# A change to a kernel

A Trainium2 kernel in raw Bass. Each change is traced through the code before it is run; then its result is given, and at the end why.

## The inputs

From the reference program:

~~~python
kernel_name = 'mk_dlrm_tower_d1_rec_r8_f54a12'
~~~

The reference program's inputs, by name, type and shape:

~~~text
r_dense_t: float32 [2048, 256]
ids: int32 [2048, 26]
tbl_0: float32 [12500, 64]
tbl_1: float32 [125000, 64]
tbl_2: float32 [1000, 64]
tbl_3: float32 [1250, 64]
tbl_4: float32 [1000, 64]
tbl_5: float32 [1000, 64]
tbl_6: float32 [12500, 64]
tbl_7: float32 [12500, 64]
tbl_8: float32 [12500, 64]
tbl_9: float32 [1000, 64]
tbl_10: float32 [1250, 64]
tbl_11: float32 [1000, 64]
tbl_12: float32 [1000, 64]
tbl_13: float32 [1000, 64]
tbl_14: float32 [1250, 64]
tbl_15: float32 [12500, 64]
tbl_16: float32 [1000, 64]
tbl_17: float32 [12500, 64]
tbl_18: float32 [1250, 64]
tbl_19: float32 [125000, 64]
tbl_20: float32 [125000, 64]
tbl_21: float32 [1250, 64]
tbl_22: float32 [1000, 64]
tbl_23: float32 [1000, 64]
tbl_24: float32 [1250, 64]
tbl_25: float32 [1250, 64]
W_top1: float32 [768, 512]
b_top1: float32 [512]
W_top2: float32 [512, 256]
b_top2: float32 [256]
W_top3: float32 [256, 1]
L0_rec_Wd: float32 [128, 256]
L0_rec_gd: float32 [128]
L0_rec_bd: float32 [128]
L0_rec_Ws: float32 [128, 64]
L0_rec_gs: float32 [128]
L0_rec_bs: float32 [128]
L0_rec_Wsi: float32 [32, 26]
L0_rec_gsi: float32 [32]
L0_rec_bsi: float32 [32]
L0_rec_Wl: float32 [512, 528]
L0_rec_gl: float32 [512]
L0_rec_bl: float32 [512]
~~~

## The kernel

This version passes the check below. Parts that the changes do not touch are left out, as marked.

~~~python
import math
from contextlib import ExitStack
import concourse.bass as bass
from concourse import mybir
FP32 = mybir.dt.float32
INT32 = mybir.dt.int32
ALU = mybir.AluOpType
ACT = mybir.ActivationFunctionType
AXX = mybir.AxisListType.X
P = 128
NF, D = 26, 64
E = 128
NP = 32
DD = 256
MAXD, DIMS = 512, 384
H1, H2 = 512, 256
EPS = 1e-5
NQ = 4
NJ = P // NQ
TPG = 2
GB = TPG * P
GRAM = NP + 2
BATCHES = [range(0, 3), range(3, 6), range(6, 9), range(9, 13)]
PIECES = 8
SW = [NP - 8 * q for q in range(4)]
SB = [8 * sum(SW[:q]) for q in range(4)]
ROW_X = 8 * sum(SW)
ROW_S = ROW_X + NP
ROW_SX = ROW_S + NP
ROW_ONE = ROW_SX + 1
RC = 6
LASTK = ROW_ONE + 1 - 5 * P
def tri(i, j):
    return i * (i - 1) // 2 + j
def after(engine, sem, value):
    if not isinstance(value, int) or value > 0:
        engine.wait_ge(sem, value)
        if not isinstance(value, int) and engine.engine in (mybir.EngineType.Activation, mybir.EngineType.Pool, mybir.EngineType.SP):
            engine.nop(nofuse=True)
def tower(nc, a, out):
    T = a["ids"].shape[0] // P
    G = T // TPG
    LAG = 2
    tables = [a[f"tbl_{f}"] for f in range(NF)]
    with ExitStack() as ctx:
        def sb(name, shape, dt=FP32):
            return ctx.enter_context(nc.sbuf_tensor(name, shape, dt))
        def sem(name):
            return ctx.enter_context(nc.semaphore(name))
        ws = sb("ws", [P, D]); wsi = sb("wsi", [NP, NF]); wd = sb("wd", [P, DD])
        gs = sb("gs", [P, 1]); bs = sb("bs", [P, 1]); gd = sb("gd", [P, 1]); bd = sb("bd", [P, 1])
        gsi = sb("gsi", [P, NP]); bsi = sb("bsi", [P, NP]); gl = sb("gl", [P, 3]); bl = sb("bl", [P, 3])
        w1 = sb("w1", [P, 5, H1]); w2 = sb("w2", [P, 4, H2]); w3 = sb("w3", [P, 2])
        b1 = sb("b1", [P, 4]); b2 = sb("b2", [P, 2])
        ident = sb("ident", [P, P]); center = sb("center", [P, P]); center_p = sb("center_p", [NP, NP])
        ones = sb("ones", [P, P]); mean_e = sb("mean_e", [P, P]); mean_o = sb("mean_o", [P, P])
        wsc = sb("wsc", [P, 2, D])
        wsg = sb("wsg", [P, 2, D])
        gram_w = sb("gram_w", [P, P])
        proj = [sb(f"proj{h}", [P, E]) for h in range(2)]
        mix = sb("mix", [P, NQ * NP])
        bias_y = sb("bias_y", [P, NP])
        wdt = sb("wdt", [P, 2, E])
# ... lines 64 to 81 left out
        V = [sb(f"V{h}", [P, P, GRAM]) for h in range(2)]
        wl = V[0][:, :, :].rearrange("p s c -> p (s c)")[:, 0:4 * 528].rearrange("p (o r) -> p o r", o=4)
        wlr = V[1][:, :, :].rearrange("p s c -> p (s c)")[:, 0:4 * RC * P].rearrange("p (o r) -> p o r", o=4)
        zs = sb("zs", [P, GRAM, TPG, NJ])
        sxr = sb("sxr", [1, NQ, TPG, NJ])
        zt = sb("zt", [P, RC, GB])
        dense = sb("dense", [P, TPG, DD]); dense_l = sb("dense_l", [P, TPG, DD])
        dt = sb("dt", [P, 2, NQ, TPG, NJ]); dtl = sb("dtl", [P, 2, NQ, TPG, NJ])
        sqx = sb("sqx", [P, GB]); sdx = sb("sdx", [P, GB]); rx = sb("rx", [P, GB]); xn = sb("xn", [P, GB]); xt = sb("xt", [P, NQ, TPG, NJ])
        o_sb = sb("o_sb", [P, 4, GB]); sqo = sb("sqo", [P, 4, GB]); sdo = sb("sdo", [P, GB]); ro = sb("ro", [P, GB]); z = sb("z", [P, 3, GB])
        h1 = sb("h1", [P, 4, GB]); h2 = sb("h2", [P, 2, GB]); y_sb = sb("y_sb", [1, NQ, TPG, NJ])
        bank = [ctx.enter_context(nc.psum_tensor(f"bank{i}", [P, 512], FP32)) for i in range(8)]
        b_tr, b_g, b_mix, b_y, b_z, L = bank[0], bank[1], bank[2], bank[3:5], bank[5], bank[6:8]
        by_sample = [nc.dram_tensor(f"by_sample{h}", (NF, P, D), FP32, kind="Internal").ap() for h in range(2)]
        rows = nc.dram_tensor("rows", (ROW_SX + 1, GB), FP32, kind="Internal").ap()
        w_small, w_wl, w_mlp = sem("w_small"), sem("w_wl"), sem("w_mlp")
        ident_ready, consts_ready, const_chain = sem("ident_ready"), sem("consts_ready"), sem("const_chain")
        prep_mm, prep_dve = sem("prep_mm"), sem("prep_dve")
        idx_loaded = [sem(f"idx_loaded{h}") for h in range(2)]
        gathered = [sem(f"gathered{h}") for h in range(2)]
        emb_transposed, embt_copied, gw_done = sem("emb_transposed"), sem("embt_copied"), sem("gw_done")
        prod_done, varn_done, varm_done, stdn_done, rstdn_done, nrm_ready = (
            sem("prod_done"), sem("varn_done"), sem("varm_done"), sem("stdn_done"), sem("rstdn_done"), sem("nrm_ready"))
        nrm_stored = [sem(f"nrm_stored{h}") for h in range(2)]
        byn_loaded = [sem(f"byn_loaded{h}") for h in range(2)]
        mix_done, mixed_copied, proj_done = sem("mix_done"), sem("mixed_copied"), sem("proj_done")
        y_biased, y_squared, vary_done, stdy_done, rstdy_done, y_scaled = (
            sem("y_biased"), sem("y_squared"), sem("vary_done"), sem("stdy_done"), sem("rstdy_done"), sem("y_scaled"))
        x_in_v = sem("x_in_v")
        gram_done, zs_copied, rows_stored, rows_loaded = sem("gram_done"), sem("zs_copied"), sem("rows_stored"), sem("rows_loaded")
        dense_loaded, densel_loaded = sem("dense_loaded"), sem("densel_loaded")
        x_transposed, dt_copied, x_projected, x_squared, x_var, x_std, x_step, x_ready = (
            sem("x_transposed"), sem("dt_copied"), sem("x_projected"), sem("x_squared"), sem("x_var"), sem("x_std"), sem("x_step"), sem("x_ready"))
        o_done, o_copied, o_squared, o_var, o_std, o_rstd, z_ready = (
            sem("o_done"), sem("o_copied"), sem("o_squared"), sem("o_var"), sem("o_std"), sem("o_rstd"), sem("z_ready"))
        l_transposed, dtl_copied, h1_done, h1_relued, h2_done, h2_relued, y_done, y_copied, out_stored = (
            sem("l_transposed"), sem("dtl_copied"), sem("h1_done"), sem("h1_relued"), sem("h2_done"), sem("h2_relued"),
            sem("y_done"), sem("y_copied"), sem("out_stored"))
        N_SMALL, N_MLP, W_WL = 10, 7, 1
        PREP = {}
        ids_v = a["ids"].rearrange("(t p) f -> p t f", p=P)
        dense_v = a["r_dense_t"].rearrange("(t p) f -> p t f", p=P)
        out_v = out.rearrange("(g t q j) d -> g q t (j d)", g=G, t=TPG, q=NQ)
        def column(x):
            return x.rearrange("(p o) -> p o", o=1)
        def iterations(engine, body, end=G):
            for i in range(LAG):
                body(i)
            with engine.Fori(LAG, end) as i:
                body(i)
            for i in range(end, G + LAG):
                body(i)
        def stages(i):
            if not isinstance(i, int):
                return [(True, True, True)] * TPG, True, True
            live = [tuple(0 <= TPG * i + s - back < T for back in range(3)) for s in range(TPG)]
            return live, i < G, i >= LAG
        def lagging(i, s, k, lag):
            back = 1 if k >= lag else 2
            tile = TPG * i + s - back
            if isinstance(tile, int) and not 0 <= tile < T:
                return None
            return tile, (k - lag) % PIECES, (s - back) % 2
        block = ctx.enter_context(nc.Block())
        @block.sync
        def _(sp):
            def load(dst, src, s, slow=False):
                sp.dma_start(dst, src, allow_slow_non_contiguous=slow).then_inc(s, 16)
            for h in range(2):
                load(idx[h][:, :], ids_v[:, h, :], idx_loaded[h])
            load(ws[:, :], a["L0_rec_Ws"], w_small)
            load(gs[:, :], column(a["L0_rec_gs"]), w_small)
            load(bs[:, :], column(a["L0_rec_bs"]), w_small)
            load(wsi[:, :], a["L0_rec_Wsi"], w_small)
            load(wd[:, :], a["L0_rec_Wd"], w_small)
            load(gd[:, :], column(a["L0_rec_gd"]), w_small)
            load(bd[:, :], column(a["L0_rec_bd"]), w_small)
            load(gsi[:, :], a["L0_rec_gsi"].rearrange("(o p) -> o p", o=1).broadcast_to([P, NP]), w_small)
            load(bsi[:, :], a["L0_rec_bsi"].rearrange("(o p) -> o p", o=1).broadcast_to([P, NP]), w_small)
            load(b2[:, :], a["b_top2"].rearrange("(c p) -> p c", p=P), w_small, True)
            load(wl[:, :, :], a["L0_rec_Wl"].rearrange("(c p) r -> p c r", p=P), w_wl)
            load(gl[:, :], a["L0_rec_gl"][0:DIMS].rearrange("(c p) -> p c", p=P), w_mlp, True)
            load(bl[:, :], a["L0_rec_bl"][0:DIMS].rearrange("(c p) -> p c", p=P), w_mlp, True)
            load(b1[:, :], a["b_top1"].rearrange("(c p) -> p c", p=P), w_mlp, True)
            load(w3[:, :], a["W_top3"].rearrange("(c p) o -> p (c o)", p=P), w_mlp, True)
            load(w1[:, 0:3, :], a["W_top1"][0:DIMS, :].rearrange("(c p) m -> p c m", p=P), w_mlp)
            load(w1[:, 3:5, :], a["W_top1"][MAXD:, :].rearrange("(c p) m -> p c m", p=P), w_mlp)
            load(w2[:, :, :], a["W_top2"].rearrange("(c p) m -> p c m", p=P), w_mlp)
            def body(i):
                live, front, back = stages(i)
                if front:
                    after(sp, dt_copied, 2 * i)
                    sp.dma_start(dense[:, :, :], dense_v[:, bass.ds(TPG * i, TPG), :]).then_inc(dense_loaded, 16)
                if back:
                    after(sp, dtl_copied, 2 * (i - LAG))
                    sp.dma_start(dense_l[:, :, :], dense_v[:, bass.ds(TPG * (i - LAG), TPG), :]).then_inc(densel_loaded, 16)
                for s in range(TPG):
                    t = TPG * i + s
                    if live[s][0]:
                        if not isinstance(i, int) or i + 1 < G:
                            after(sp, gathered[s], 16 * NF * (i + 1))
                            sp.dma_start(idx[s][:, :], ids_v[:, bass.ds(t + TPG, 1), :].rearrange("p t f -> p (t f)")).then_inc(idx_loaded[s], 16)
                        after(sp, nrm_ready, t + 1)
                        sp.dma_start(by_sample[s].rearrange("n l d -> l n d"), nrm[s][:, :, :]).then_inc(nrm_stored[s], 16)
                        after(sp, nrm_stored[s], 16 * (i + 1))
                        after(sp, mix_done, 4 * (t - 1))
                        for q in range(NQ):
                            sp.dma_start(byn[s][32 * q:32 * q + NF, :, :],
                                         by_sample[s][:, NJ * q:NJ * (q + 1), :]).then_inc(byn_loaded[s], 16)
                    if s == 1 and live[s][2]:
                        g = i - 1
                        after(sp, zs_copied, 5 * TPG * (g + 1))
                        after(sp, rows_loaded, 32 * g)
                        for q in range(NQ):
                            cols = rows[:, 2 * NJ * q:2 * NJ * (q + 1)]
                            for k in range(4):
                                dst = cols[SB[k]:SB[k] + 8 * SW[k], :].rearrange("(i p) c -> p i c", i=8)
                                sp.dma_start(dst, zs[32 * q + 8 * k:32 * q + 32, 8 * k:8 * k + 8, :, :]
                                             .rearrange("p i t j -> p i (t j)")).then_inc(rows_stored, 16)
                            dst = cols[ROW_X:ROW_X + 2 * NP, :].rearrange("(i p) c -> p i c", i=2)
                            sp.dma_start(dst, zs[32 * q:32 * q + 32, NP:NP + 2, :, :].rearrange("p i t j -> p i (t j)")
                                         ).then_inc(rows_stored, 16)
                        sp.dma_start(rows[ROW_SX:ROW_SX + 1, :], sxr[:, :, :, :].rearrange("p q t j -> p (q t j)")
                                     ).then_inc(rows_stored, 16)
                        after(sp, rows_stored, 16 * 21 * (g + 1))
                        after(sp, o_done, 2 * g)
                        sp.dma_start(zt[:, 0:5, :], rows[0:5 * P, :].rearrange("(c k) b -> k c b", k=P)).then_inc(rows_loaded, 16)
                        sp.dma_start(zt[0:ROW_SX + 1 - 5 * P, 5, :], rows[5 * P:ROW_SX + 1, :]).then_inc(rows_loaded, 16)
                if back:
                    after(sp, y_copied, i - LAG + 1)
                    g = i - LAG
                    sp.dma_start(out_v[bass.ds(g, 1), :, :, :], y_sb[:, :, :, :]).then_inc(out_stored, 16)
            iterations(sp, body, G - 1)
            sp.wait_ge(out_stored, 16 * G)
        @block.gpsimd
        def _(pool):
            nc.gpsimd.memset(ident[:, :], 0.0).then_inc(ident_ready, 1)
            pool.wait_ge(ident_ready, 1)
            nc.gpsimd.affine_select(out=ident[:, :], in_=ident[:, :], compare_op=ALU.not_equal, fill=1.0, base=0,
                                    pattern=[[-1, P]], channel_multiplier=1).then_inc(ident_ready, 1)
            def body(i):
                for s in range(TPG):
                    t = TPG * i + s
                    after(pool, nrm_ready, t - 1)
                    after(pool, idx_loaded[s], 16 * (i + 1))
                    for f in range(NF):
                        pool.indirect_dma_start(out=emb[s][:, f, :], out_offset=None, in_=tables[f],
                                                in_offset=bass.IndirectOffsetOnAxis(ap=idx[s][:, f:f + 1], axis=0)
                                                ).then_inc(gathered[s], 16)
            for i in range(2):
                body(i)
            with pool.Fori(2, G) as i:
                body(i)
        @block.tensor
        def _(pe):
            pe.wait_ge(w_small, 16 * N_SMALL)
            pe.wait_ge(consts_ready, 1)
            nc.tensor.matmul(bank[0][:, 0:D], center[:, :], ws[:, :], start=True, stop=True).then_inc(prep_mm, 1)
            nc.tensor.matmul(bank[1][0:NF, 0:NP], wsi[:, :], center_p[:, :], start=True, stop=True).then_inc(prep_mm, 1)
            for c in range(2):
                last = nc.tensor.matmul(bank[2][:, c * E:(c + 1) * E], wd[:, c * P:(c + 1) * P], center[:, :], start=True, stop=True)
            last.then_inc(prep_mm, 1)
            pe.wait_ge(prep_dve, 1)
            nc.tensor.matmul(bank[3][:, 0:P], wsc[:, :, :].rearrange("p a d -> p (a d)"),
                             wsc[:, :, :].rearrange("p a d -> p (a d)"), start=True, stop=True).then_inc(prep_mm, 1)
            nc.tensor.transpose(bank[4][:, 0:E], wsg[:, :, :].rearrange("p a d -> p (a d)"), ident[:, :]).then_inc(prep_mm, 1)
            pe.wait_ge(prep_dve, 2)
            nc.tensor.matmul(bank[5][:, 0:NP], ones[0:NF, :], mix[0:NF, 0:NP], start=True, stop=True).then_inc(prep_mm, 1)
            pe.wait_ge(w_mlp, 16 * N_MLP)
            for m in range(4):
                for c in range(3):
                    last = nc.tensor.matmul(bank[6][:, m:m + 1], w1[:, c, m * P:(m + 1) * P], bl[:, c:c + 1],
                                            start=(c == 0), stop=(c == 2))
            last.then_inc(prep_mm, 1)
            pe.wait_ge(prep_dve, 3)
            for c in range(RC):
                if c >= 2:
                    pe.wait_ge(prep_dve, 4 + c - 2 + 1)
                else:
                    pe.wait_ge(prep_dve, 4)
                for oc in range(4):
                    last = nc.tensor.transpose(bank[6 + c % 2][:, oc * P:(oc + 1) * P], wlr[:, oc, c * P:(c + 1) * P], ident[:, :])
                last.then_inc(prep_mm, 1)
            pe.wait_ge(prep_dve, 4 + RC)
            def slot(i, s, live):
                t = TPG * i + s
                tb, tc = t - 1, t - 2
                sb_, sc = (s + 1) % 2, s
                A, B, C = live
                for k in range(PIECES):
                    if B and k % 2 == 0:
                        g = k // 2
                        if k == 0:
# ... lines 275 to 318 left out
                    yield k
            def body(i):
                live, front, back = stages(i)
                g = i - LAG
                for s in range(TPG):
                    for k in slot(i, s, live[s]):
# ... lines 325 to 340 left out
                        if front and p == 2:
                            after(pe, x_squared, i + 1)
                            nc.tensor.matmul(L[0][:, 0:GB], mean_e[:, :], sqx[:, :], start=True, stop=True).then_inc(x_var, 1)
                        if back and 4 <= p < 8:
                            oc = p - 4
# ... lines 346 to 370 left out
                        for m in {11: (0, 1), 12: (2, 3)}.get(p, ()) if back else ():
# ... lines 372 to 378 left out
                            if m % 2:
                                last.then_inc(h1_done, 1)
                        if back and p == 14:
                            after(pe, h1_relued, 4 * (g + 1))
                            for m in range(2):
                                for c in range(4):
                                    last = nc.tensor.matmul(L[1][:, m * GB:(m + 1) * GB], w2[:, c, m * P:(m + 1) * P], h1[:, c, :],
                                                            start=(c == 0), stop=(c == 3))
                            last.then_inc(h2_done, 1)
                        if back and p == 15:
                            after(pe, h2_relued, 2 * (g + 1))
                            for c in range(2):
                                last = nc.tensor.matmul(L[0][0:1, 0:GB], w3[:, c:c + 1], h2[:, c, :], start=(c == 0), stop=(c == 1))
                            last.then_inc(y_done, 1)
            iterations(pe, body)
        @block.scalar
        def _(act):
            act.wait_ge(prep_dve, 4 + RC)
            def slot(i, s, live):
                t = TPG * i + s
                tb, tc = t - 1, t - 2
                A, B, C = live
                for k in range(PIECES):
                    if B and k % 2 == 0:
                        g = k // 2
                        after(act, mix_done, 4 * tb + g + 1)
                        after(act, proj_done, 8 * tb + 2 * g - 2)
                        nc.scalar.activation(mixed[g % 2][:, :], b_mix[:, :], ACT.Copy).then_inc(mixed_copied, 1)
                    if A and k < 4:
                        c0, c1 = BATCHES[k][0], BATCHES[k][-1] + 1
                        after(act, emb_transposed, 4 * t + k + 1)
                        after(act, gw_done, 4 * t + k - 3)
                        nc.scalar.activation(embt[:, c0:c1, :], b_tr[:, 0:(c1 - c0) * P].rearrange("p (c l) -> p c l", l=P),
                                             ACT.Copy).then_inc(embt_copied, 1)
                    if C and k % 2:
                        r = k // 2
                        after(act, gram_done, 4 * tc + r + 1)
                        if r == 0:
                            after(act, rows_stored, 16 * 21 * (i - 1))
                        nc.scalar.activation(zs[:, :, s, 8 * r:8 * r + 8].rearrange("p c j -> p j c"),
                                             b_z[:, 0:8 * GRAM].rearrange("p (j c) -> p j c", c=GRAM), ACT.Copy).then_inc(zs_copied, 1)
                        if r == 3:
                            nc.scalar.activation(sxr[:, :, s, :], b_z[0:1, 8 * GRAM:8 * GRAM + P].rearrange("p (q j) -> p q j", q=NQ),
                                                 ACT.Copy).then_inc(zs_copied, 1)
                    at = lagging(i, s, k, 1)
                    if at:
                        u, n, _ = at
                        after(act, y_biased, 8 * u + n + 1)
                        after(act, vary_done, 8 * u + n - 1)
                        nc.scalar.activation(sq[n % 2][:, :, :], yb[n % 4][:, :, :], ACT.Square, scale=NP ** -0.5
                                             ).then_inc(y_squared, 1)
                    at = lagging(i, s, k, 2)
                    if at:
                        u, n, _ = at
                        after(act, vary_done, 8 * u + n + 1)
                        after(act, rstdy_done, 8 * u + n - 1)
                        nc.scalar.activation(std_y[n % 2][:, :], var_y[n % 2][:, :], ACT.Sqrt, bias=eps[:, 0:1]).then_inc(stdy_done, 1)
                    if A and k == 4:
                        after(act, varm_done, t + 1)
                        after(act, rstdn_done, t)
                        nc.scalar.activation(std_n[:, :], var_m[:, :], ACT.Sqrt, bias=eps[:, 0:1]).then_inc(stdn_done, 1)
                    yield k
            def body(i):
                live, front, back = stages(i)
                g = i - LAG
                for s in range(TPG):
                    for k in slot(i, s, live[s]):
                        p = PIECES * s + k
                        if front and p == 1:
                            after(act, x_transposed, i + 1)
                            after(act, x_projected, i)
                            for tt in range(TPG):
                                nc.scalar.activation(dt[:, :, :, tt, :], L[0][:, 2 * tt * P:2 * (tt + 1) * P]
                                                     .rearrange("p (f q j) -> p f q j", f=2, q=NQ), ACT.Copy).then_inc(dt_copied, 1)
                        if front and p == 2:
                            after(act, x_projected, i + 1)
                            after(act, x_var, i)
                            nc.scalar.activation(sqx[:, :], L[1][:, 0:GB], ACT.Square).then_inc(x_squared, 1)
                        if front and p == 3:
                            after(act, x_var, i + 1)
                            after(act, x_step, 2 * i)
                            nc.scalar.activation(sdx[:, :], L[0][:, 0:GB], ACT.Sqrt, bias=eps[:, 0:1]).then_inc(x_std, 1)
                        if back and p in (6, 8):
                            h = (p - 6) // 2
                            after(act, o_done, 2 * g + h + 1)
                            after(act, z_ready, g)
                            after(act, o_var, g)
                            nc.scalar.activation(o_sb[:, 2 * h:2 * h + 2, :], L[h][:, :].rearrange("p (c b) -> p c b", c=2), ACT.Copy
                                                 ).then_inc(o_copied, 1)
                            nc.scalar.activation(sqo[:, 2 * h:2 * h + 2, :], L[h][:, :].rearrange("p (c b) -> p c b", c=2), ACT.Square
                                                 ).then_inc(o_squared, 1)
                        if back and p == 10:
                            after(act, o_var, g + 1)
                            after(act, o_rstd, g)
                            nc.scalar.activation(sdo[:, :], L[0][:, 0:GB], ACT.Sqrt, bias=eps[:, 0:1]).then_inc(o_std, 1)
                            after(act, l_transposed, g + 1)
                            after(act, h1_done, 2 * g)
                            for tt in range(TPG):
                                nc.scalar.activation(dtl[:, :, :, tt, :], L[1][:, 2 * tt * P:2 * (tt + 1) * P]
                                                     .rearrange("p (f q j) -> p f q j", f=2, q=NQ), ACT.Copy).then_inc(dtl_copied, 1)
                        if back and p in (12, 13):
                            h = p - 12
                            after(act, h1_done, 2 * g + h + 1)
                            after(act, h2_done, g)
                            for m in (2 * h, 2 * h + 1):
                                nc.scalar.activation(h1[:, m, :], L[1 - h][:, (m % 2) * GB:(m % 2 + 1) * GB], ACT.Relu,
                                                     bias=b1p[:, m:m + 1]).then_inc(h1_relued, 1)
                        if back and p == 15:
                            after(act, h2_done, g + 1)
                            after(act, y_done, g)
                            for m in range(2):
                                nc.scalar.activation(h2[:, m, :], L[1][:, m * GB:(m + 1) * GB], ACT.Relu,
                                                     bias=b2[:, m:m + 1]).then_inc(h2_relued, 1)
                        if back and p == 15:
                            after(act, y_done, g + 1)
                            after(act, out_stored, 16 * g)
                            nc.scalar.activation(y_sb[:, :, :, :].rearrange("p q t j -> p (q t j)"), L[0][0:1, 0:GB], ACT.Copy
                                                 ).then_inc(y_copied, 1)
            iterations(act, body)
        @block.vector
        def _(dve):
            chain = [0]
            def link(ins):
                chain[0] += 1
                ins.then_inc(const_chain, 1)
                dve.wait_ge(const_chain, chain[0])
            nc.vector.memset(eps[:, :], EPS)
            nc.vector.memset(ones[:, :], 1.0)
            nc.vector.memset(mean_e[:, :], 1.0 / E)
            nc.vector.memset(mean_o[:, :], 1.0 / MAXD)
            for x in (proj[0], proj[1], gram_w, mix):
                nc.vector.memset(x[:, :], 0.0)
            for h in range(2):
                nc.vector.memset(byn[h][:, :, :], 0.0)
            nc.vector.memset(zt[64:96, RC - 1, :], 1.0)
            link(nc.vector.memset(wlr[:, :, :], 0.0))
            dve.wait_ge(ident_ready, 2)
            nc.vector.tensor_scalar(center[:, :], ident[:, :], -1.0 / E, None, ALU.add)
            nc.vector.tensor_scalar(center_p[:, :], ident[0:NP, 0:NP], -1.0 / NP, None, ALU.add).then_inc(consts_ready, 1)
            dve.wait_ge(w_small, 16 * N_SMALL)
            dve.wait_ge(prep_mm, 1)
            for h in range(2):
                nc.vector.tensor_copy(wsc[:, h, :], bank[0][:, 0:D])
                last = nc.vector.tensor_scalar(wsg[:, h, :], bank[0][:, 0:D], gs[:, 0:1], None, ALU.mult)
            last.then_inc(prep_dve, 1)
            dve.wait_ge(prep_mm, 2)
            for q in range(NQ):
                last = nc.vector.tensor_copy(mix[32 * q:32 * q + NF, NP * q:NP * (q + 1)], bank[1][0:NF, 0:NP])
            last.then_inc(prep_dve, 1)
            dve.wait_ge(prep_mm, 3)
            nc.vector.tensor_copy(wdt[:, :, :], bank[2][:, 0:2 * E].rearrange("p (c e) -> p c e", c=2))
            dve.wait_ge(prep_mm, 5)
            for h in range(2):
                r = slice(64 * h, 64 * h + 64)
                nc.vector.tensor_scalar(gram_w[r, r], bank[3][r, r], 1.0 / E, None, ALU.mult)
                nc.vector.tensor_copy(proj[h][r, :], bank[4][r, 0:E])
            dve.wait_ge(prep_mm, 6)
            nc.vector.tensor_scalar(bias_y[:, :], bank[5][:, 0:NP], bs[:, 0:1], None, ALU.mult)
            dve.wait_ge(w_wl, 16 * W_WL)
            for p in range(NP):
                for k in range((p + 7) // 8):
                    n = min(8, p - 8 * k)
                    at = SB[k] + p - 8 * k
                    src = tri(p + 1, 8 * k + 1)
                    nc.vector.tensor_copy(wlr[:, :, at:at + SW[k] * (n - 1) + 1:SW[k]], wl[:, :, src:src + n])
                last = nc.vector.tensor_copy(wlr[:, :, ROW_X + p:ROW_X + p + 1], wl[:, :, tri(p + 1, 0):tri(p + 1, 0) + 1])
            link(last)
            def strip(k):
                return wlr[:, :, SB[k]:SB[k] + 8 * SW[k]].rearrange("o c (i p) -> o c i p", i=8)
            def over(x, k, axis):
                v = x[:, 8 * k:8 * k + 8].unsqueeze(2) if axis == 0 else x[:, 8 * k:NP].unsqueeze(1)
                return v.unsqueeze(1).broadcast_to([P, 4, 8, SW[k]])
            for k in range(4):
                tmp = wtmp[:, :, :, 0:SW[k]]
                link(nc.vector.tensor_tensor(tmp, strip(k), over(bsi, k, 1), ALU.mult))
                link(nc.vector.tensor_reduce(u2[:, :, 8 * k:8 * k + 8], tmp, AXX, ALU.add))
            link(nc.vector.tensor_tensor(wtmp[:, :, 0, :], u2[:, :, :], bsi[:, :].unsqueeze(1).broadcast_to([P, 4, NP]), ALU.mult))
            link(nc.vector.tensor_reduce(wlr[:, :, ROW_ONE:ROW_ONE + 1], wtmp[:, :, 0, :], AXX, ALU.add))
            link(nc.vector.tensor_scalar(wlr[:, :, ROW_ONE:ROW_ONE + 1], wlr[:, :, ROW_ONE:ROW_ONE + 1], float(E), None, ALU.mult))
            for k in range(4):
                tmp = wtmp[:, :, :, 0:SW[k]]
                link(nc.vector.tensor_tensor(tmp, strip(k), over(bsi, k, 0), ALU.mult))
                link(nc.vector.tensor_reduce(u1[:, :, 8 * k:NP] if k == 0 else wtmp2[:, :, 0:SW[k]], tmp.rearrange("o c i p -> o c p i"), AXX, ALU.add))
                if k:
                    link(nc.vector.tensor_tensor(u1[:, :, 8 * k:NP], u1[:, :, 8 * k:NP], wtmp2[:, :, 0:SW[k]], ALU.add))
            link(nc.vector.tensor_tensor(u1[:, :, :], u1[:, :, :], u2[:, :, :], ALU.add))
            gp = gsi[:, :].unsqueeze(1).broadcast_to([P, 4, NP])
            link(nc.vector.tensor_tensor(wlr[:, :, ROW_S:ROW_S + NP], u1[:, :, :], gp, ALU.mult))
            wx = wlr[:, :, ROW_X:ROW_X + NP]
            link(nc.vector.tensor_tensor(wtmp[:, :, 0, :], wx, bsi[:, :].unsqueeze(1).broadcast_to([P, 4, NP]), ALU.mult))
            link(nc.vector.tensor_reduce(wlr[:, :, ROW_SX:ROW_SX + 1], wtmp[:, :, 0, :], AXX, ALU.add))
            link(nc.vector.tensor_tensor(wx, wx, gp, ALU.mult))
            for k in range(4):
                g = gpq[:, :, 0:SW[k]]
                link(nc.vector.tensor_tensor(g, gsi[:, 8 * k:8 * k + 8].unsqueeze(2).broadcast_to([P, 8, SW[k]]),
                                             gsi[:, 8 * k:NP].unsqueeze(1).broadcast_to([P, 8, SW[k]]), ALU.mult))
                link(nc.vector.tensor_tensor(strip(k), strip(k), g.unsqueeze(1).broadcast_to([P, 4, 8, SW[k]]), ALU.mult))
            nc.vector.tensor_copy(gpq[:, 0, :], gsi[:, :]).then_inc(prep_dve, 1)
            dve.wait_ge(prep_mm, 7)
            dve.wait_ge(w_mlp, 16 * N_MLP)
            nc.vector.tensor_tensor(b1p[:, :], bank[6][:, 0:4], b1[:, :], ALU.add).then_inc(prep_dve, 1)
            for c in range(3):
                nc.vector.tensor_scalar(w1[:, c, :], w1[:, c, :], gl[:, c:c + 1], None, ALU.mult)
            for c in range(RC):
                dve.wait_ge(prep_mm, 8 + c)
                link(nc.vector.tensor_reduce(wmean[:, c:c + 1], bank[6 + c % 2][:, :], AXX, ALU.add))
                link(nc.vector.tensor_scalar(wmean[:, c:c + 1], wmean[:, c:c + 1], -1.0 / MAXD, None, ALU.mult))
                nc.vector.tensor_scalar(wlt[:, c, :], bank[6 + c % 2][:, :], wmean[:, c:c + 1], None, ALU.add).then_inc(prep_dve, 1)
            for h in range(2):
                nc.vector.memset(V[h][:, :, NP + 1:NP + 2], 1.0)
            def variance(tb, k, par):
                after(dve, y_squared, 8 * tb + k + 1)
                after(dve, stdy_done, 8 * tb + k - 1)
                nc.vector.tensor_reduce(var_y[k % 2][:, :], sq[k % 2][:, :, :], AXX, ALU.add).then_inc(vary_done, 1)
            def scale(tb, k, par):
                g, j2 = k // 2, k % 2
                after(dve, stdy_done, 8 * tb + k + 1)
                nc.vector.reciprocal(rstd_y[k % 2][:, :], std_y[k % 2][:, :]).then_inc(rstdy_done, 1)
                after(dve, rstdy_done, 8 * tb + k + 1)
                dst = V[par][:, :, :].rearrange("e (q m h) c -> e m q h c", q=NQ, h=2)[:, 4 * g:4 * g + 4, :, j2, 0:NP]
                nc.vector.tensor_tensor(dst, yb[k % 4][:, :, :].rearrange("e (m q) p -> e m q p", m=4),
                                        rstd_y[k % 2][:, :].rearrange("e (m q) -> e m q", m=4).unsqueeze(3).broadcast_to([P, 4, NQ, NP]),
                                        ALU.mult).then_inc(y_scaled, 1)
            def slot(i, s, live):
                t = TPG * i + s
                tb = t - 1
                A, B, C = live
                for k in range(PIECES):
                    if B:
                        if k == 0:
                            after(dve, gram_done, 4 * (tb - 1))
                            gx = i if s == 1 else i - 1
                            after(dve, x_ready, gx + 1)
                            nc.vector.tensor_copy(V[(s + 1) % 2][:, :, NP].rearrange("e (q j) -> e q j", q=NQ),
                                                  xt[:, :, (s + 1) % 2, :]).then_inc(x_in_v, 1)
                    at = lagging(i, s, k, 1)
                    if at:
                        u, n, _ = at
                        after(dve, proj_done, 8 * u + n + 1)
                        after(dve, y_scaled, 8 * u + n - 3)
                        nc.vector.tensor_tensor(yb[n % 4][:, :, :], b_y[n % 2][:, :].rearrange("e (s p) -> e s p", p=NP),
                                                bias_y[:, :].unsqueeze(1).broadcast_to([P, 16, NP]), ALU.add).then_inc(y_biased, 1)
                    at = lagging(i, s, k, 2)
                    if at:
                        variance(*at)
                    if A and k < 4:
                        c0, c1 = BATCHES[k][0], BATCHES[k][-1] + 1
                        n0, n1 = 2 * c0, 2 * c1
                        after(dve, gw_done, 4 * t + k + 1)
                        after(dve, varn_done, 4 * t + k - 1)
                        nc.vector.tensor_tensor(prod[k % 2][:, 0:n1 - n0, :], b_g[:, 0:(n1 - n0) * D].rearrange("p (n d) -> p n d", d=D),
                                                emb[s][:, n0:n1, :], ALU.mult).then_inc(prod_done, 1)
                        after(dve, prod_done, 4 * t + k + 1)
                        nc.vector.tensor_reduce(var_n[:, n0:n1], prod[k % 2][:, 0:n1 - n0, :], AXX, ALU.add).then_inc(varn_done, 1)
                    if A and k == 4:
                        after(dve, varn_done, 4 * t + 4)
                        nc.vector.tensor_scalar(var_m[:, :], var_n[:, :], 0.0, None, ALU.max).then_inc(varm_done, 1)
                    if A and k == 5:
                        after(dve, stdn_done, t + 1)
                        nc.vector.reciprocal(rstd_n[:, :], std_n[:, :]).then_inc(rstdn_done, 1)
                        after(dve, rstdn_done, t + 1)
                        after(dve, nrm_stored[s], 16 * i)
                        nc.vector.tensor_tensor(nrm[s][:, :, :], emb[s][:, :, :], rstd_n[:, :].unsqueeze(2).broadcast_to([P, NF, D]),
                                                ALU.mult).then_inc(nrm_ready, 1)
                    at = lagging(i, s, k, 3)
                    if at:
                        scale(*at)
                    yield k
            def body(i):
                live, front, back = stages(i)
                g = i - LAG
                for s in range(TPG):
                    for k in slot(i, s, live[s]):
                        p = PIECES * s + k
                        if front and p == 3:
                            after(dve, x_std, i + 1)
                            nc.vector.reciprocal(rx[:, :], sdx[:, :]).then_inc(x_step, 1)
                            after(dve, x_step, 2 * i + 1)
                            nc.vector.tensor_tensor(xn[:, :], L[1][:, 0:GB], rx[:, :], ALU.mult).then_inc(x_step, 1)
                            after(dve, x_step, 2 * i + 2)
                            after(dve, x_in_v, 2 * i)
                            nc.vector.tensor_scalar(xt[:, :, :, :].rearrange("p q t j -> p (q t j)"), xn[:, :], gd[:, 0:1], bd[:, 0:1],
                                                    ALU.mult, ALU.add).then_inc(x_ready, 1)
                        if back and p == 10:
                            after(dve, o_std, g + 1)
                            nc.vector.reciprocal(ro[:, :], sdo[:, :]).then_inc(o_rstd, 1)
                            after(dve, o_rstd, g + 1)
                            after(dve, o_copied, 2 * (g + 1))
                            after(dve, h1_done, 2 * g)
                            nc.vector.tensor_tensor(z[:, :, :], o_sb[:, 0:3, :], ro[:, :].unsqueeze(1).broadcast_to([P, 3, GB]), ALU.mult
                                                    ).then_inc(z_ready, 1)
            iterations(dve, body)
_NAMES = (["r_dense_t", "ids"] + [f"tbl_{f}" for f in range(NF)] + ["W_top1", "b_top1", "W_top2", "b_top2", "W_top3"]
          + [f"L0_rec_{n}" for n in ("Wd", "gd", "bd", "Ws", "gs", "bs", "Wsi", "gsi", "bsi", "Wl", "gl", "bl")])
def kernel(**inputs):
# ... lines 674 to 678 left out
    for name in _NAMES:
        x = np.ascontiguousarray(inputs[name])
        arrays[f"in_{name}"] = x
        aps[name] = nc.dram_tensor(f"in_{name}", x.shape, mybir.dt.from_np(x.dtype), kind="ExternalInput").ap()
    out = nc.dram_tensor("out_y", (inputs["ids"].shape[0], 1), FP32, kind="ExternalOutput").ap()
# ... lines 684 to 687 left out
~~~

## The check

Each version is built for the chip and then run in the instruction-level simulator with its race detector on. The run must end, and the outputs must be finite and agree with the reference within bounds. A version can fail by a data race, a semaphore race, a deadlock, NaN or inf, wrong values, a read of memory that it has not written, or a refusal by the build. The simulator fills memory that was never written with NaN and refuses most reads of bytes that still belong to an earlier tile. The race detector takes semaphore waits and drains, with what follows from them, as order. Queue order serves between TensorE's matmuls and transposes, except in the row-tile case below; on another engine it does not order a compute instruction's write after an earlier compute instruction's read, whatever the distance. It also counts as data races, when nothing orders them, two engines on one PSUM bank and 32-partition quadrant, reads included; two matmuls from different row tiles of one tiling mode into one bank and quadrant; and two Pool instructions in which different Q7 cores both read or both write the same 16 partitions, the cores being counted from each operand's start partition. A wait on an engine's compute instruction covers its earlier compute instructions. Most reads of SBUF or PSUM bytes last written under another tensor's name are refused, padding included.

## Change 1, to the kernel above

~~~diff
--- before.py
+++ after.py
@@ -96,7 +96,7 @@
         rows = nc.dram_tensor("rows", (ROW_SX + 1, GB), FP32, kind="Internal").ap()
         w_small, w_wl, w_mlp = sem("w_small"), sem("w_wl"), sem("w_mlp")
         ident_ready, consts_ready, const_chain = sem("ident_ready"), sem("consts_ready"), sem("const_chain")
-        prep_mm, prep_dve = sem("prep_mm"), sem("prep_dve")
+        prep_mm, prep_dve, wlr_act = sem("prep_mm"), sem("prep_dve"), sem("wlr_act")
         idx_loaded = [sem(f"idx_loaded{h}") for h in range(2)]
         gathered = [sem(f"gathered{h}") for h in range(2)]
         emb_transposed, embt_copied, gw_done = sem("emb_transposed"), sem("embt_copied"), sem("gw_done")
@@ -117,8 +117,7 @@
         l_transposed, dtl_copied, h1_done, h1_relued, h2_done, h2_relued, y_done, y_copied, out_stored = (
             sem("l_transposed"), sem("dtl_copied"), sem("h1_done"), sem("h1_relued"), sem("h2_done"), sem("h2_relued"),
             sem("y_done"), sem("y_copied"), sem("out_stored"))
-        N_SMALL, N_MLP, W_WL = 10, 7, 1
-        PREP = {}
+        N_SMALL, N_MLP, N_WL = 8, 7, 3
         ids_v = a["ids"].rearrange("(t p) f -> p t f", p=P)
         dense_v = a["r_dense_t"].rearrange("(t p) f -> p t f", p=P)
         out_v = out.rearrange("(g t q j) d -> g q t (j d)", g=G, t=TPG, q=NQ)
@@ -142,6 +141,14 @@
             if isinstance(tile, int) and not 0 <= tile < T:
                 return None
             return tile, (k - lag) % PIECES, (s - back) % 2
+        def wlr_copies(parity):
+            for p in range(parity, NP, 2):
+                for k in range((p + 7) // 8):
+                    n = min(8, p - 8 * k)
+                    at = SB[k] + p - 8 * k
+                    src = tri(p + 1, 8 * k + 1)
+                    yield wlr[:, :, at:at + SW[k] * (n - 1) + 1:SW[k]], wl[:, :, src:src + n]
+                yield wlr[:, :, ROW_X + p:ROW_X + p + 1], wl[:, :, tri(p + 1, 0):tri(p + 1, 0) + 1]
         block = ctx.enter_context(nc.Block())
         @block.sync
         def _(sp):
@@ -156,10 +163,7 @@
             load(wd[:, :], a["L0_rec_Wd"], w_small)
             load(gd[:, :], column(a["L0_rec_gd"]), w_small)
             load(bd[:, :], column(a["L0_rec_bd"]), w_small)
-            load(gsi[:, :], a["L0_rec_gsi"].rearrange("(o p) -> o p", o=1).broadcast_to([P, NP]), w_small)
-            load(bsi[:, :], a["L0_rec_bsi"].rearrange("(o p) -> o p", o=1).broadcast_to([P, NP]), w_small)
             load(b2[:, :], a["b_top2"].rearrange("(c p) -> p c", p=P), w_small, True)
-            load(wl[:, :, :], a["L0_rec_Wl"].rearrange("(c p) r -> p c r", p=P), w_wl)
             load(gl[:, :], a["L0_rec_gl"][0:DIMS].rearrange("(c p) -> p c", p=P), w_mlp, True)
             load(bl[:, :], a["L0_rec_bl"][0:DIMS].rearrange("(c p) -> p c", p=P), w_mlp, True)
             load(b1[:, :], a["b_top1"].rearrange("(c p) -> p c", p=P), w_mlp, True)
@@ -169,14 +173,19 @@
             load(w2[:, :, :], a["W_top2"].rearrange("(c p) m -> p c m", p=P), w_mlp)
             def body(i):
                 live, front, back = stages(i)
-                if front:
-                    after(sp, dt_copied, 2 * i)
-                    sp.dma_start(dense[:, :, :], dense_v[:, bass.ds(TPG * i, TPG), :]).then_inc(dense_loaded, 16)
-                if back:
-                    after(sp, dtl_copied, 2 * (i - LAG))
-                    sp.dma_start(dense_l[:, :, :], dense_v[:, bass.ds(TPG * (i - LAG), TPG), :]).then_inc(densel_loaded, 16)
                 for s in range(TPG):
                     t = TPG * i + s
+                    if s == 1:
+                        if not isinstance(i, int) or i + 1 < G:
+                            after(sp, dt_copied, 2 * (i + 1))
+                            sp.dma_start(dense[:, :, :], dense_v[:, bass.ds(TPG * (i + 1), TPG), :]).then_inc(dense_loaded, 16)
+                        if not isinstance(i, int) or 0 <= i + 1 - LAG < G:
+                            after(sp, dtl_copied, 2 * (i - LAG))
+                            sp.dma_start(dense_l[:, :, :], dense_v[:, bass.ds(TPG * (i + 1 - LAG), TPG), :]).then_inc(densel_loaded, 16)
+                        if not isinstance(i, int) or i > LAG:
+                            g = i - 1 - LAG
+                            after(sp, y_copied, g + 1)
+                            sp.dma_start(out_v[bass.ds(g, 1), :, :, :], y_sb[:, :, :, :]).then_inc(out_stored, 16)
                     if live[s][0]:
                         if not isinstance(i, int) or i + 1 < G:
                             after(sp, gathered[s], 16 * NF * (i + 1))
@@ -207,11 +216,16 @@
                         after(sp, o_done, 2 * g)
                         sp.dma_start(zt[:, 0:5, :], rows[0:5 * P, :].rearrange("(c k) b -> k c b", k=P)).then_inc(rows_loaded, 16)
                         sp.dma_start(zt[0:ROW_SX + 1 - 5 * P, 5, :], rows[5 * P:ROW_SX + 1, :]).then_inc(rows_loaded, 16)
-                if back:
-                    after(sp, y_copied, i - LAG + 1)
-                    g = i - LAG
-                    sp.dma_start(out_v[bass.ds(g, 1), :, :, :], y_sb[:, :, :, :]).then_inc(out_stored, 16)
-            iterations(sp, body, G - 1)
+            sp.dma_start(dense[:, :, :], dense_v[:, 0:TPG, :]).then_inc(dense_loaded, 16)
+            body(0)
+            body(1)
+            body(2)
+            with sp.Fori(3, G - 1) as i:
+                body(i)
+            for i in range(G - 1, G + LAG):
+                body(i)
+            sp.wait_ge(y_copied, G)
+            sp.dma_start(out_v[G - 1:G, :, :, :], y_sb[:, :, :, :]).then_inc(out_stored, 16)
             sp.wait_ge(out_stored, 16 * G)
         @block.gpsimd
         def _(pool):
@@ -241,19 +255,18 @@
             for c in range(2):
                 last = nc.tensor.matmul(bank[2][:, c * E:(c + 1) * E], wd[:, c * P:(c + 1) * P], center[:, :], start=True, stop=True)
             last.then_inc(prep_mm, 1)
-            pe.wait_ge(prep_dve, 1)
-            nc.tensor.matmul(bank[3][:, 0:P], wsc[:, :, :].rearrange("p a d -> p (a d)"),
-                             wsc[:, :, :].rearrange("p a d -> p (a d)"), start=True, stop=True).then_inc(prep_mm, 1)
-            nc.tensor.transpose(bank[4][:, 0:E], wsg[:, :, :].rearrange("p a d -> p (a d)"), ident[:, :]).then_inc(prep_mm, 1)
-            pe.wait_ge(prep_dve, 2)
-            nc.tensor.matmul(bank[5][:, 0:NP], ones[0:NF, :], mix[0:NF, 0:NP], start=True, stop=True).then_inc(prep_mm, 1)
             pe.wait_ge(w_mlp, 16 * N_MLP)
             for m in range(4):
                 for c in range(3):
                     last = nc.tensor.matmul(bank[6][:, m:m + 1], w1[:, c, m * P:(m + 1) * P], bl[:, c:c + 1],
                                             start=(c == 0), stop=(c == 2))
             last.then_inc(prep_mm, 1)
+            pe.wait_ge(prep_dve, 2)
+            nc.tensor.matmul(bank[3][:, 0:P], wsc[:, :, :].rearrange("p a d -> p (a d)"),
+                             wsc[:, :, :].rearrange("p a d -> p (a d)"), start=True, stop=True).then_inc(prep_mm, 1)
+            nc.tensor.transpose(bank[4][:, 0:E], wsg[:, :, :].rearrange("p a d -> p (a d)"), ident[:, :]).then_inc(prep_mm, 1)
             pe.wait_ge(prep_dve, 3)
+            nc.tensor.matmul(bank[5][:, 0:NP], ones[0:NF, :], mix[0:NF, 0:NP], start=True, stop=True).then_inc(prep_mm, 1)
             for c in range(RC):
                 if c >= 2:
                     pe.wait_ge(prep_dve, 4 + c - 2 + 1)
@@ -393,6 +406,14 @@
             iterations(pe, body)
         @block.scalar
         def _(act):
+            act.dma_start(wl[:, :, :], a["L0_rec_Wl"].rearrange("(c p) r -> p c r", p=P)).then_inc(w_wl, 16)
+            act.dma_start(gsi[:, :], a["L0_rec_gsi"].rearrange("(o p) -> o p", o=1).broadcast_to([P, NP])).then_inc(w_wl, 16)
+            act.dma_start(bsi[:, :], a["L0_rec_bsi"].rearrange("(o p) -> o p", o=1).broadcast_to([P, NP])).then_inc(w_wl, 16)
+            act.wait_ge(const_chain, 1)
+            act.wait_ge(w_wl, 16 * N_WL)
+            for dst, src in wlr_copies(1):
+                last = nc.scalar.activation(dst, src, ACT.Copy)
+            last.then_inc(wlr_act, 1)
             act.wait_ge(prep_dve, 4 + RC)
             def slot(i, s, live):
                 t = TPG * i + s
@@ -515,34 +536,11 @@
             dve.wait_ge(ident_ready, 2)
             nc.vector.tensor_scalar(center[:, :], ident[:, :], -1.0 / E, None, ALU.add)
             nc.vector.tensor_scalar(center_p[:, :], ident[0:NP, 0:NP], -1.0 / NP, None, ALU.add).then_inc(consts_ready, 1)
-            dve.wait_ge(w_small, 16 * N_SMALL)
-            dve.wait_ge(prep_mm, 1)
-            for h in range(2):
-                nc.vector.tensor_copy(wsc[:, h, :], bank[0][:, 0:D])
-                last = nc.vector.tensor_scalar(wsg[:, h, :], bank[0][:, 0:D], gs[:, 0:1], None, ALU.mult)
-            last.then_inc(prep_dve, 1)
-            dve.wait_ge(prep_mm, 2)
-            for q in range(NQ):
-                last = nc.vector.tensor_copy(mix[32 * q:32 * q + NF, NP * q:NP * (q + 1)], bank[1][0:NF, 0:NP])
-            last.then_inc(prep_dve, 1)
-            dve.wait_ge(prep_mm, 3)
-            nc.vector.tensor_copy(wdt[:, :, :], bank[2][:, 0:2 * E].rearrange("p (c e) -> p c e", c=2))
-            dve.wait_ge(prep_mm, 5)
-            for h in range(2):
-                r = slice(64 * h, 64 * h + 64)
-                nc.vector.tensor_scalar(gram_w[r, r], bank[3][r, r], 1.0 / E, None, ALU.mult)
-                nc.vector.tensor_copy(proj[h][r, :], bank[4][r, 0:E])
-            dve.wait_ge(prep_mm, 6)
-            nc.vector.tensor_scalar(bias_y[:, :], bank[5][:, 0:NP], bs[:, 0:1], None, ALU.mult)
-            dve.wait_ge(w_wl, 16 * W_WL)
-            for p in range(NP):
-                for k in range((p + 7) // 8):
-                    n = min(8, p - 8 * k)
-                    at = SB[k] + p - 8 * k
-                    src = tri(p + 1, 8 * k + 1)
-                    nc.vector.tensor_copy(wlr[:, :, at:at + SW[k] * (n - 1) + 1:SW[k]], wl[:, :, src:src + n])
-                last = nc.vector.tensor_copy(wlr[:, :, ROW_X + p:ROW_X + p + 1], wl[:, :, tri(p + 1, 0):tri(p + 1, 0) + 1])
+            dve.wait_ge(w_wl, 16 * N_WL)
+            for dst, src in wlr_copies(0):
+                last = nc.vector.tensor_copy(dst, src)
             link(last)
+            dve.wait_ge(wlr_act, 1)
             def strip(k):
                 return wlr[:, :, SB[k]:SB[k] + 8 * SW[k]].rearrange("o c (i p) -> o c i p", i=8)
             def over(x, k, axis):
@@ -574,11 +572,30 @@
                                              gsi[:, 8 * k:NP].unsqueeze(1).broadcast_to([P, 8, SW[k]]), ALU.mult))
                 link(nc.vector.tensor_tensor(strip(k), strip(k), g.unsqueeze(1).broadcast_to([P, 4, 8, SW[k]]), ALU.mult))
             nc.vector.tensor_copy(gpq[:, 0, :], gsi[:, :]).then_inc(prep_dve, 1)
-            dve.wait_ge(prep_mm, 7)
+            dve.wait_ge(w_small, 16 * N_SMALL)
+            dve.wait_ge(prep_mm, 1)
+            for h in range(2):
+                nc.vector.tensor_copy(wsc[:, h, :], bank[0][:, 0:D])
+                last = nc.vector.tensor_scalar(wsg[:, h, :], bank[0][:, 0:D], gs[:, 0:1], None, ALU.mult)
+            last.then_inc(prep_dve, 1)
+            dve.wait_ge(prep_mm, 2)
+            for q in range(NQ):
+                last = nc.vector.tensor_copy(mix[32 * q:32 * q + NF, NP * q:NP * (q + 1)], bank[1][0:NF, 0:NP])
+            last.then_inc(prep_dve, 1)
+            dve.wait_ge(prep_mm, 4)
             dve.wait_ge(w_mlp, 16 * N_MLP)
             nc.vector.tensor_tensor(b1p[:, :], bank[6][:, 0:4], b1[:, :], ALU.add).then_inc(prep_dve, 1)
             for c in range(3):
                 nc.vector.tensor_scalar(w1[:, c, :], w1[:, c, :], gl[:, c:c + 1], None, ALU.mult)
+            dve.wait_ge(prep_mm, 3)
+            nc.vector.tensor_copy(wdt[:, :, :], bank[2][:, 0:2 * E].rearrange("p (c e) -> p c e", c=2))
+            dve.wait_ge(prep_mm, 6)
+            for h in range(2):
+                r = slice(64 * h, 64 * h + 64)
+                nc.vector.tensor_scalar(gram_w[r, r], bank[3][r, r], 1.0 / E, None, ALU.mult)
+                nc.vector.tensor_copy(proj[h][r, :], bank[4][r, 0:E])
+            dve.wait_ge(prep_mm, 7)
+            nc.vector.tensor_scalar(bias_y[:, :], bank[5][:, 0:NP], bs[:, 0:1], None, ALU.mult)
             for c in range(RC):
                 dve.wait_ge(prep_mm, 8 + c)
                 link(nc.vector.tensor_reduce(wmean[:, c:c + 1], bank[6 + c % 2][:, :], AXX, ALU.add))
~~~

### Trace

1. Hunks in order.
 - a) New semaphore `wlr_act`.
 - b) `N_SMALL` 10→8, `W_WL` 1 becomes `N_WL` 3, `PREP` removed.
 - c) New generator `wlr_copies(parity)` over `wl` (in V[0]) and `wlr` (in V[1]).
 - d) SP no longer loads `gsi`, `bsi`, `wl`.
 - e) SP body: the `dense`, `dense_l` and output DMAs move to the start of `s == 1`, shifted by one group; the loop is peeled as 0, 1, 2, Fori(3, G-1), tail, with a first `dense` load and a last output store.
 - f) PE prologue: the `bank[6]` matmuls move before banks 3, 4, 5, with new `prep_dve` values.
 - g) ACT issues the three `w_wl` loads and does the odd-`p` copies.
 - h) DVE does the even-`p` copies, and its bank work moves after the `wlr` algebra.

2. Counts for b, d and g. The remaining `w_small` loads are ws, gs, bs, wsi, wd, gd, bd, b2: 8, matching `N_SMALL`. `w_wl` gets three increments of 16, and both waiters ask for 48, the full total, so no partial DMA can meet the wait. `gsi` and `bsi` are first read on DVE after that wait. `PREP` has no printed use.

3. Do ACT and DVE collide in `wlr`? The strides `SW` are 32, 24, 16, 8 and the bases `SB` are 0, 256, 448, 576, all even. A column is `SB[k] + p - 8k + SW[k]*i`, so its parity is that of `p`. `ROW_X` = 640 is even too. The two sets are disjoint. ACT's writes follow the memset of `wlr` through `act.wait_ge(const_chain, 1)`, which that memset's link raises first; later links come in DVE order and only increase the count. DVE's strip reads come after its own link and `dve.wait_ge(wlr_act, 1)`, and the last ACT copy covers the earlier ones. The later V memsets on DVE come behind the same wait, so ACT's reads of `wl` are finished. ACT Copy from SBUF to SBUF in fp32 is legal. This place closes.

4. Prologue numbering, f and h. `prep_dve` is now 1 = gpq copy (wlr complete), 2 = wsg, 3 = mix, 4 = b1p, then 4+1..4+RC. `prep_mm` is 1 = bank 0, 2 = bank 1, 3 = bank 2, 4 = bank 6, 5 = bank 3, 6 = bank 4, 7 = bank 5, 8.. = transposes.
 - PE waits 2 before reading `wsc`/`wsg`, 3 before `mix`, 4 before overwriting `bank[6]`. The b1p read of that bank is increment 4, so it is done.
 - DVE waits 4 before b1p and before scaling `w1`, 3 for `wdt`, 6 for banks 3 and 4, 7 for bank 5.
 - Cycle? DVE reaches `prep_dve` 3 needing only `prep_mm` 2 of PE, and b1p needing 4, which PE issues after `w_small`, `consts_ready` and `w_mlp`, with no wait on `prep_dve`. No cycle.
 - `bias_y`, `gram_w`, `proj` and `wdt` are ordered before the main loop by the wmean links and by `4 + RC`.

5. SP `dense`. At `s == 1` of body i the load of group i+1 waits `dt_copied` 2(i+1). ACT copies group i at p == 1 of body i and each group adds 2, so that value means groups 0..i are copied, and with them the PE transposes. At i=0: the wait is 2, and group 0 was loaded in front of `body(0)`. Is the wait reachable? SP has already passed `nrm_ready` 2i+1 in s == 0, which needs ACT at k == 4, past p == 1. It closes.

6. SP output. At body i the store of g = i-3 waits `y_copied` i-2, produced at p == 15 of body i-1. Body 3 stores 0, body G+1 stores G-2, and the last lines store G-1 after `y_copied` G. ACT rewrites `y_sb` after `out_stored` 16g. Cycle? ACT's body i-1 needs the rows SP moved in body i-2. It closes.

7. SP `dense_l`. The new lines are `after(sp, dtl_copied, 2 * (i - LAG))` followed by a load of group `i + 1 - LAG`. The group moved by one; did the wait move with it? Before, group g waited for 2g: all earlier groups copied. Now group g' = i-1 waits 2(i-2) = 2(g'-1), one group short.
 - i=1: loads group 0, wait value -2, skipped.
 - i=2: loads group 1, wait value 0, skipped by `value > 0`.
 - i=3: loads group 2, wait 2: group 0 copied, group 1 not asked for.
 - Last, i=G: loads group G-1, wait 2(G-2), so group G-2 is not covered.

8. When does PE read group g out of `dense_l`? The transpose lines are left out, but ACT bounds them: in body i = g+2, ACT reads `L[1]` as `o` at p == 8 (h = 1, whole bank), and at p == 10 reads `L[1][:, 2*tt*P:...]` after `l_transposed` g+1, for both tt also the whole bank. So those transposes fill `L[1]` after ACT's p == 8 read in body g+2, in the s == 1 half.

9. Does another wait on SP order body 2's load of group 1 after those transposes? SP's waits up to that point are `gathered`, `nrm_ready` 5, `nrm_stored`, `mix_done` 12 and `dt_copied` 6. `nrm_ready` 5 is DVE at k == 5 of s == 0, body 2; `dt_copied` 6 is ACT at p == 1, body 2; `mix_done` 12 concerns tiles 0 to 2. All precede p == 8. Nothing carries `l_transposed` 1 or `dtl_copied` 2. The DMA for group 1 may write `dense_l` before or while PE transposes group 0.

10. The two DMAs themselves: group 0 at body 1 and group 1 at body 2 write the same `dense_l` bytes with no wait by SP on `densel_loaded`. The Trainium skill's DMA page says that DMAs through one engine or queue are not ordered and that only the completion semaphore orders them. But after group 0's load SP waits in body 1 for `nrm_stored[1]` 32, the full count of a later 128-partition DMA on the same queue, and each engine's increment lands only after its earlier writes, so write after write is closed here; the only consumer is the later transpose. Both DMAs raise `densel_loaded`; the wait line is left out.

11. Does anything hang? Too weak a wait adds no blocking. If simulated timing favours the early load, the tower also reads group 1's rows for group 0, giving wrong values, but the detector works on order rather than values.

12. Weighing. The prologue split, the renumbering, and the `dense` and output moves hold. The `dense_l` prefetch kept the wait of the unshifted load, so from body 2 on its DMA is unordered against the transposes of the preceding group, on every schedule. Wrong values are second. The forecast is a data race on `dense_l`.

Verdict before the run: it fails with a data race (chance of passing: 4 in 100).

### Result

The version failed with a data race.

~~~text
RaceCondition: Single-core race (core 0)
READ(dense_l) without proper synchronization with prior op WRITE(dense_l) that updates densel_loaded to 32, but this READ only waited on densel_loaded >= 16. The prior op is SDMA packets on HWDGE queue of SP (qSPDynamicHW) engines 0,1,2,3,4,5,6,7,8,9,10,11,12,13,14,15 (#75 on engine 0).
Prior Instruction I-150 :  SP DMACopy out=[dt.float32@dense_l_set:[[512, 128], [256, 2], [1, 256]]] in=[dt.float32@in_r_dense_t_set+65536:[[256, 128], [32768, 2], [1, 256]]] queue=qSPDynamicHW mode=Copy oob_is_err=True cce_op=AluOpType.bypass single_packet=False ant_dge_precooked=True  update:S[densel_loaded]+=16
Current Instruction I-1985 :  PE Matmult wait:S[densel_loaded]>=R[PE_tmp_1982] out=[dt.float32@bank7_set:[[512, 128], [1, 128]]] in=[dt.float32@ident_set:[[128, 128], [1, 128]], dt.float32@dense_l_set:[[512, 128], [1, 128]]] start_tensor_calc=True stop_tensor_calc=True is_transpose=True tile_size=(128, 128) tile_position=(0, 0) 
  F
~~~

## Trying a fix

Step 7 found it. I-150, at offset 65536 = 2*128*256, is body 2's load of group 1 and takes `densel_loaded` to 32; I-1985 is group 0's transpose into `bank7`, waiting for 16. The SP wait must ask for group `i - LAG` too.

~~~diff
--- before.py
+++ after.py
@@ -181,5 +181,5 @@
                             sp.dma_start(dense[:, :, :], dense_v[:, bass.ds(TPG * (i + 1), TPG), :]).then_inc(dense_loaded, 16)
                         if not isinstance(i, int) or 0 <= i + 1 - LAG < G:
-                            after(sp, dtl_copied, 2 * (i - LAG))
+                            after(sp, dtl_copied, 2 * (i + 1 - LAG))
                             sp.dma_start(dense_l[:, :, :], dense_v[:, bass.ds(TPG * (i + 1 - LAG), TPG), :]).then_inc(densel_loaded, 16)
                         if not isinstance(i, int) or i > LAG:
~~~

Body 2 now waits for `dtl_copied` 2, which follows group 0's transposes and hence its load. The new risk is a deadlock: SP in body i waits for ACT at p == 10 of that body. The rows and `dense_l` group needed there were moved in body i-1, tile 2i's `byn` in s == 0, and y_sb's store is needed only at p == 15. No cycle appears; left-out PE lines and a hidden second fault remain the doubt. Chance of passing: 90 in 100.

The patched version passed the check.

The pass bears out the cause and the forecast's reading that the new wait closes no cycle; that reading leans on left-out PE lines, and the patched version was not run on a chip. The patch cures the fault, and group g is still loaded in body g+1. In exchange, SP's later work in s == 1, the previous output store included, is queued behind ACT's p == 10 copies.

## Why change 1 failed

The rule: a load into a single buffer must follow the last use of the group before it, so the load of group g into `dense_l` must follow the transposes of group g-1, which a wait for `dtl_copied` 2g ensures. The rule comes from the check, whose race detector takes waits, and what follows from them, as order. Before the change the load was of group `i - LAG`, and the same expression gave it 2g.

A chip could also give wrong results. The DMA could overwrite rows still to be read.

The trace in hindsight. Step 9's list of waits is incomplete: SP's waits in body 1 on `zs_copied` 10 and `rows_stored` 336 also lie before that load. They concern ACT copies of body 1 and SP's own stores, so they do not cover the transposes either. Step 7 decided it, and its values recount correctly, in body G as well. Step 9's conclusion holds with it.

Step 8 placed the transposes by inference, since their lines are left out; the message confirms PE transposing `dense_l` into `bank7`, which is `L[1]`.

The message does not report step 10's pair of loads, since it names a PE read against a load. In the patched version `dtl_copied` 2g also implies that the earlier load landed.

To carry over. When a prefetch into a single buffer moves to an earlier iteration, recompute its buffer-free wait for the group now loaded: group g must wait until groups 0 to g-1 have been consumed, and the first trips show whether the wait vanishes.
